# A change to a kernel

A Trainium2 kernel in Tile. Each change is traced through the code before it is run; then its result is given, and at the end why.

## The inputs

From the reference program:

~~~python
kernel_name = 'mk_gnn_ffn_d1_gnn_r8_0d09bc'
_drawn_inputs = setup_inputs
def setup_inputs(seed: int=0):
    np.random.seed(seed)
    _w = jnp.asarray
    def _rec_inputs():
        import jax
        import jax.numpy as jnp
        _gk = jax.random.key(seed)
        x = -0.000125 + 0.9999 * jax.random.normal(jax.random.fold_in(_gk, 1), (8192, 512), jnp.float32)
        src = jax.random.randint(jax.random.fold_in(_gk, 2), (131072,), 0, 8192, jnp.int32)
        dst = jax.random.randint(jax.random.fold_in(_gk, 3), (131072,), 0, 8192, jnp.int32)
        _o = jnp.argsort(dst, stable=True)
        src = src[_o]
        dst = dst[_o]
        edge_weight = jax.random.uniform(jax.random.fold_in(_gk, 12), (131072,), jnp.float32, 0.0, 0.999998)
        return (x, src, dst, edge_weight)
    x, src, dst, edge_weight = _rec_inputs()
    def _L0_gnn_setup():
        import jax, jax.numpy as jnp
        import numpy as np
        N_NODES = 8192
        N_EDGES = 65536
        FEAT_DIM = 512
        EMBED_DIM = 512
        key = jax.random.key(seed)
        k1, k2, k3, k4, k5 = jax.random.split(key, 5)
        x = jax.random.normal(k1, (N_NODES, FEAT_DIM), dtype=jnp.float32)
        limit = float(np.sqrt(6.0 / (EMBED_DIM + FEAT_DIM)))
        weight = jax.random.uniform(k2, (EMBED_DIM, FEAT_DIM), dtype=jnp.float32, minval=-limit, maxval=limit)
        row = jax.random.randint(k3, (N_EDGES,), 0, N_NODES, dtype=jnp.int64)
        col = jax.random.randint(k4, (N_EDGES,), 0, N_NODES, dtype=jnp.int64)
        vals = jax.random.uniform(k5, (N_EDGES,), dtype=jnp.float32)
        return {'x': x, 'weight': weight, 'row': row, 'col': col, 'vals': vals}
    _L0_gnn_all = _L0_gnn_setup()
    _L0_gnn_in = {k: v for k, v in _L0_gnn_all.items() if k in ('weight',)}
    del _L0_gnn_all
    def _L0_ffn_setup():
        import jax, jax.numpy as jnp
        import numpy as np
        MARK_AX = 0
        OP_MUL = 1
        OPCODE_BASE = 2
        ALU_LO, ALU_HI = (64, 80)
        AX_CARRY_LO, AX_CARRY_HI = (96, 112)
        OUTPUT_LO, OUTPUT_HI = (128, 144)
        NIB_A, NIB_B, RESULT, OP_START = (0, 1, 2, 3)
        GE_DIM = 160
        N_POS = 8
        N_LAYERS = 7
        OPCODE = 27
        def _decode_nibble(x16):
            return jnp.argmax(x16 > 0.5, axis=-1).astype(x16.dtype)
        key = jax.random.key(seed)
        k1, k2, k3 = jax.random.split(key, 3)
        x_bd = jax.random.uniform(k1, (4, 1024, 512), dtype=jnp.float32)
        W = jax.random.normal(k2, (N_LAYERS, GE_DIM, GE_DIM), dtype=jnp.float32) * 0.05
        b = jax.random.normal(k3, (N_LAYERS, GE_DIM), dtype=jnp.float32) * 0.01
        return {'x_bd': x_bd, 'W': W, 'b': b}
    _L0_ffn_all = _L0_ffn_setup()
    _L0_ffn_in = {k: v for k, v in _L0_ffn_all.items() if k in ('W', 'b')}
    del _L0_ffn_all
    return {'x': x, 'src': src, 'dst': dst, 'edge_weight': edge_weight, 'L0_gnn_weight': _L0_gnn_in['weight'], 'L0_ffn_W': _L0_ffn_in['W'], 'L0_ffn_b': _L0_ffn_in['b']}
def setup_inputs(seed=0):
    import zlib
    import numpy as np
    out = dict(_drawn_inputs(seed))
    spreads = {}
    factors = {}
    for name, (base, spread) in spreads.items():
        noise = np.random.default_rng([zlib.crc32(name.encode()), seed]).standard_normal(out[name].shape)
        drawn = base * np.exp(spread * noise) if base else spread * noise
        out[name] = jnp.asarray(drawn.astype(out[name].dtype))
    for name, factor in factors.items():
        out[name] = (out[name] * factor).astype(out[name].dtype)
    return out
~~~

## The kernel

This version passes the check below. Parts that the changes do not touch are left out, as marked.

~~~python
from contextlib import ExitStack
import concourse.bass as bass
import concourse.tile as tile
from concourse import mybir
from concourse.masks import make_identity
from concourse._compat import with_exitstack
F32 = mybir.dt.float32
BF16 = mybir.dt.bfloat16
I32 = mybir.dt.int32
I16 = mybir.dt.int16
AF = mybir.ActivationFunctionType
OP = mybir.AluOpType
AX = mybir.AxisListType
PSUM = bass.MemoryType.PSUM
DRAM = bass.MemoryType.DRAM
PE, DVE, ACT = mybir.EngineType.PE, mybir.EngineType.DVE, mybir.EngineType.Activation
EPS = 1e-5
ROUND = float(1 << 23)
MARK_AX, OP_MUL = 0, 1
OPVAL = 2 + 27
NIBBLES = 64
OUTPUT = 128
RESULT = 2
GE_IN = (0, 1, 3 + 27)
NPOS = 2
@with_exitstack
def tile_gnn_ffn(
    ctx: ExitStack,
    tc: tile.TileContext,
    x: bass.AP,
    src: bass.AP,
    dst: bass.AP,
    edge_weight: bass.AP,
    gnn_wT: bass.AP,
    ffn_wT: bass.AP,
    ffn_bT: bass.AP,
    out: bass.AP,
):
    nc = tc.nc
    P = 128
    N, D = x.shape
    E = src.shape[0]
    NB = N // P
    EC = E // P
    KD = D // P
    L, GE, _ = ffn_wT.shape
    GB = GE - P
    G = 4
    U, NG, SLOTS = 8, 4, 32
    GC, GQ, CAP, SUB = 8, 8, 40, 2
    GR = EC // GC
    NQ = GR // GQ
    CG = GC * GQ
    HALF = CAP // 2
    LOWS, DSTS, BITS = 8, 13, 10
    LOW = LOWS + DSTS
    FT = EC // NB + 1
    QA, CARRY = 7, 128
    TILES = (6, FT - 6)
    KEEPS = tuple(n * P // 2 for n in TILES)
    ROWS = (QA * GQ * HALF, CARRY + (NQ - QA) * GQ * HALF)
    NEEDS = (KEEPS[0] + CARRY, KEEPS[1])
    GS = 4
    STEP, SLOW, SHARE = 3, 4, 0.5
    assert E % P == 0 and D == 512 and NB == 64 and N <= 1 << DSTS and LOW + BITS <= 31
    assert N % (P * U) == 0 and GB * NG == P and all(NB * n % GS == 0 for n in TILES)
    ctx.enter_context(nc.allow_non_contiguous_dma(reason="small constants"))
    const = ctx.enter_context(tc.tile_pool(name="const", bufs=1))
    dram = ctx.enter_context(tc.tile_pool(name="dram", bufs=1, space=DRAM))
    h_rows = dram.tile([N, D], F32, name="h_rows")
    x1_rows = dram.tile([N, D], F32, name="x1_rows")
    def rows_of(ap, b, n):
        return ap[b * P : (b + n) * P, :].rearrange("(b p) d -> p b d", p=P)
    ident = const.tile([P, P], F32, name="ident")
    make_identity(nc, ident)
    ones = const.tile([P, P], F32, name="ones")
    nc.gpsimd.memset(ones, 1.0)
    eps = const.tile([P, 1], F32, name="eps")
    nc.gpsimd.memset(eps, EPS)
    lanes = const.tile([P, P], F32, name="lanes")
    nc.gpsimd.iota(lanes, pattern=[[1, P]], base=0, channel_multiplier=0,
                   allow_small_or_imprecise_dtypes=True)
    before = const.tile([P, P], F32, name="before")
    nc.gpsimd.iota(before, pattern=[[1, P]], base=0, channel_multiplier=-1,
                   allow_small_or_imprecise_dtypes=True)
    nc.vector.tensor_scalar(before, before, 0.0, None, op0=OP.is_gt)
    rev = const.tile([P, U, 64], F32, name="rev")
    nc.gpsimd.iota(rev, pattern=[[0, U * 4], [-1, 16]], base=16, channel_multiplier=0,
                   allow_small_or_imprecise_dtypes=True)
    steps = const.tile([P, U * NPOS, 16], F32, name="steps")
    nc.gpsimd.iota(steps, pattern=[[0, U * NPOS], [1, 16]], base=0, channel_multiplier=0,
                   allow_small_or_imprecise_dtypes=True)
    misfit = const.tile([1, 1], F32, name="misfit")
    flags = const.tile([1, 2], I32, name="flags")
    slots = const.tile([P, 2, U // 2, SLOTS], F32, name="slots")
    nc.gpsimd.iota(slots, pattern=[[0, U], [1, SLOTS]], base=0, channel_multiplier=0,
                   allow_small_or_imprecise_dtypes=True)
    vts = []
    for i in range(2):
        vt = const.tile([P, U * NPOS, GB], F32, name=f"vt{i}")
        nc.gpsimd.memset(vt, 0.0)
        vts.append(vt)
    at_dst = [const.tile([P, n], I32, name=f"at_dst{i}") for i, n in enumerate(KEEPS)]
    at_row = [const.tile([P, n], F32, name=f"at_row{i}") for i, n in enumerate(KEEPS)]
    at_w = [const.tile([P, n], F32, name=f"at_w{i}") for i, n in enumerate(KEEPS)]
    v_all = const.tile([P, NB * NPOS, 3], F32, name="v_all")
    over = const.tile([P, NB], F32, name="over")
    cols_all = const.tile([P, NB, 16 * NPOS], F32, name="cols_all")
    mine = const.tile([P, U // 2], F32, name="mine")
# ... lines 110 to 112 left out
    w_z = const.tile([P, L - 1, NG, P], F32, name="w_z")
    nc.gpsimd.memset(w_z, 0.0)
    AHEAD = 7
    pass_ctx = ExitStack()
    gp = pass_ctx.enter_context(tc.tile_pool(name="gp", bufs=6))
    mp = pass_ctx.enter_context(tc.tile_pool(name="mp", bufs=AHEAD + 2))
    ps_g = pass_ctx.enter_context(tc.tile_pool(name="ps_g", bufs=3, space=PSUM))
    ps_j = pass_ctx.enter_context(tc.tile_pool(name="ps_j", bufs=1, space=PSUM))
    main_ctx = ExitStack()
    xp1 = main_ctx.enter_context(tc.tile_pool(name="xp1", bufs=2))
    gw = xp1.tile([P, KD, D], F32, name="xg")
    nc.scalar.dma_start(gw, gnn_wT.rearrange("(k p) e -> p k e", p=P))
    w_a = const.tile([P, L, GE], F32, name="w_a")
    w_b = const.tile([P, L, GE], F32, name="w_b")
    w_in = const.tile([P, 1, GE], F32, name="w_in")
    wo_a = const.tile([P, 1, GB], F32, name="wo_a")
    wo_b = const.tile([P, 1, GB], F32, name="wo_b")
    b_a = const.tile([P, L], F32, name="b_a")
    b_b = const.tile([P, L], F32, name="b_b")
    b_out = const.tile([P, 1], F32, name="b_out")
    nc.gpsimd.memset(wo_a, 0.0)
    nc.gpsimd.memset(wo_b, 0.0)
    def rstd_of(pool, var_ap, n, name):
        r = pool.tile([P, n], F32, name=name)
        nc.scalar.activation(r, var_ap, AF.Sqrt, bias=eps)
        nc.vector.reciprocal(r, r)
        return r
    sort_ctx = ExitStack()
    ec = sort_ctx.enter_context(tc.tile_pool(name="ec", bufs=1))
    cells_a = ec.tile([P, max(ROWS)], F32, name="cells_a")
    cells_w = ec.tile([P, max(ROWS)], F32, name="cells_w")
    blk = ec.tile([P, NQ, GC, GQ], BF16, name="blk")
    val_a = ec.tile([P, NQ, GC, GQ], F32, name="val_a")
    val_w = ec.tile([P, NQ, GC, GQ], F32, name="val_w")
    each = ec.tile([P, NB, GQ], BF16, name="each")
    nc.gpsimd.iota(each, pattern=[[1, NB], [0, GQ]], base=0, channel_multiplier=0,
                   allow_small_or_imprecise_dtypes=True)
    lots = ec.tile([P, 2, HALF], BF16, name="lots")
    nc.gpsimd.iota(lots, pattern=[[1, 2], [2, HALF]], base=0, channel_multiplier=0,
                   allow_small_or_imprecise_dtypes=True)
    par = ec.tile([P, CG], F32, name="par")
    nc.gpsimd.iota(par.rearrange("p (a b) -> p a b", b=2), pattern=[[0, CG // 2], [1, 2]],
                   base=0, channel_multiplier=0, allow_small_or_imprecise_dtypes=True)
    above = ec.tile([P, P], BF16, name="above")
    nc.vector.tensor_copy(above, before)
    eye = ec.tile([P, P], BF16, name="eye")
    nc.vector.tensor_copy(eye, ident)
    nil = ec.tile([P, GQ * CAP], BF16, name="nil")
    nc.gpsimd.memset(nil, 0.0)
    found = ec.tile([1, 8], F32, name="found")
    good = ec.tile([1, 8], F32, name="good")
# ... lines 164 to 172 left out
    def spread_weights():
        nc.scalar.copy(wo_a[:, 0, 0:1], w_a[:, L - 1, RESULT : RESULT + 1])
        nc.scalar.copy(wo_b[:, 0, 0:1], w_b[:, L - 1, RESULT : RESULT + 1])
        for g in range(NG):
            gs = slice(GB * g, GB * (g + 1))
            nc.scalar.copy(w_z[gs, 1:, g, :], w_b[gs, 1 : L - 1, 0:P])
            nc.scalar.copy(w_z[GB * g : GB * g + 3, 0, g, :], w_in[GB * g : GB * g + 3, 0, 0:P])
    with tc.tile_pool(name="ld", bufs=1) as ld:
        src_i = ld.tile([P, EC], I32, name="src_i")
        dst_i = ld.tile([P, EC], I32, name="dst_i")
        w_f = ld.tile([P, EC], F32, name="w_f")
        low = ld.tile([P, EC], I32, name="low")
        nc.sync.dma_start(src_i, src.rearrange("(p t) -> p t", p=P))
        nc.sync.dma_start(dst_i, dst.rearrange("(p t) -> p t", p=P))
        nc.sync.dma_start(w_f, edge_weight.rearrange("(p t) -> p t", p=P))
        def by_chunk(ap):
            return ap.rearrange("p (c q g) -> p q c g", c=GC, q=NQ)
# ... lines 190 to 196 left out
        nc.vector.tensor_copy(val_w, by_chunk(w_f))
    def cut(n, parts):
        return [slice(n * i // parts, n * (i + 1) // parts) for i in range(parts)]
    def chunk(ck, ps_c, q, col, parts):
        hot = ck.tile([P, GC, NB, GQ], BF16, name="hot")
        for cs in cut(GC, parts):
            n = cs.stop - cs.start
            nc.vector.tensor_tensor(
# ... lines 205 to 208 left out
        p_base = ps_c.tile([P, NB, GQ], F32, name="p_base")
        for c in range(GC):
            nc.tensor.matmul(p_base, above, hot[:, c], start=(c == 0), stop=(c == GC - 1))
        cum = ck.tile([P, GC, NB, GQ], BF16, name="cum")
        nc.scalar.copy(cum[:, 0], p_base)
        yield STEP, 0
        for c in range(1, GC):
            nc.vector.tensor_tensor(cum[:, c], cum[:, c - 1], hot[:, c - 1], OP.add)
        for cs in cut(GC, parts):
            nc.vector.tensor_tensor(cum[:, cs], cum[:, cs], hot[:, cs], OP.mult)
        yield STEP, 2
        p_rank = ps_c.tile([P, GC, NB // GC, GQ], F32, name="p_rank")
# ... lines 221 to 225 left out
        rank = ck.tile([P, GC, GQ], F32, name="rank")
        nc.vector.tensor_reduce(rank, p_rank.rearrange("p c b g -> p c g b"), AX.X, OP.add)
        slot = ck.tile([P, CG, 1], BF16, name="slot")
        nc.vector.tensor_tensor(slot[:, :, 0], rank.rearrange("p c g -> p (c g)"), par, OP.add)
        at = ck.tile([P, CG, 2, HALF], BF16, name="at")
        ready = {}
        def prepare(c0):
# ... lines 233 to 235 left out
            n0 = c0 * GQ
            for cs in cut(n, max(1, parts * SUB // GC)):
                cs = slice(n0 + cs.start, n0 + cs.stop)
                m = cs.stop - cs.start
# ... lines 240 to 243 left out
            blocks = ck.tile([P, SUB, GQ, NB], F32, name="blocks", bufs=2)
            nc.scalar.copy(blocks, hot[:, c0 : c0 + SUB].rearrange("p c b g -> p c g b"))
            put = ck.tile([P, n, 2, 2, HALF], F32, name="put", bufs=2)
            for i, val in enumerate((val_a, val_w)):
                for cs in cut(SUB, min(parts, SUB)):
                    m = (cs.stop - cs.start) * GQ
                    v = val[:, q, c0 + cs.start : c0 + cs.stop, :].rearrange(
# ... lines 251 to 258 left out
        p_c = ps_c.tile([P, GQ, 2, HALF], F32, name="p_c")
# ... lines 260 to 262 left out
        for c0 in range(0, GC, SUB):
            blocks, put = ready.pop(c0)
            for k in range(SUB * GQ):
                c, g = divmod(k, GQ)
                last = c0 + SUB == GC and k == SUB * GQ - 1
                for h in range(2):
                    nc.tensor.matmul(p_c[h * NB : (h + 1) * NB, g], blocks[:, c, g, :], put[:, k, h],
                                     start=False, stop=last)
            prepare(c0 + 2 * SUB)
            if c0 + SUB < GC:
# ... lines 273 to 276 left out
    def squeeze(part, sq, ps_q, parts):
        ROW, KEEP, NEED = ROWS[part], KEEPS[part], NEEDS[part]
        word = sq.tile([P, ROW], I32, name="word", bufs=2)
        free = sq.tile([P, ROW], F32, name="w2", bufs=2)
        dist = sq.tile([P, ROW], F32, name="w2", bufs=2)
        far = sq.tile([P, ROW], I32, name="go")
        nc.vector.tensor_scalar(free, cells_a[:, :ROW], 0.0, None, op0=OP.is_equal)
        for cs in cut(ROW, parts):
            nc.vector.tensor_tensor_scan(
                dist[:, cs], free[:, cs], free[:, cs],
                dist[:, cs.start - 1 : cs.start] if cs.start else 0.0, op0=OP.add, op1=OP.max)
        empty = sq.tile([P, 2], F32, name="empty")
# ... lines 289 to 295 left out
        p_n = ps_q.tile([1, 2, P], F32, name="p_n", bufs=1)
        for i in range(2):
            nc.tensor.matmul(p_n[:, i, :], empty[:, i : i + 1], ident, start=True, stop=True)
        nc.vector.tensor_scalar(free, free, -1.0, 1.0, op0=OP.mult, op1=OP.add)
        for cs in cut(ROW, parts):
            nc.vector.tensor_tensor(dist[:, cs], dist[:, cs], free[:, cs], OP.mult)
        nc.vector.tensor_copy(word, cells_a[:, :ROW])
        yield SLOW, SHARE
        nc.vector.tensor_copy(far, dist)
        for cs in cut(ROW, parts):
            nc.vector.scalar_tensor_tensor(word[:, cs], far[:, cs], LOW, word[:, cs],
                                           op0=OP.logical_shift_left, op1=OP.bitwise_or)
# ... lines 308 to 325 left out
        for bit in range(LOW, LOW + BITS):
# ... lines 327 to 329 left out
            go = sq.tile([P, ROW], I32, name="go")
            nc.vector.tensor_scalar(go[:, : m + s], word[:, : m + s], 31 - bit, 31,
                                    op0=OP.logical_shift_left, op1=OP.arith_shift_right)
            stay = sq.tile([P, ROW], I32, name="word", bufs=2)
            w2 = sq.tile([P, ROW], F32, name="w2", bufs=2)
            nc.scalar.copy(w2[:, :n], wt[:, :n])
            for cs in cut(n, parts):
                nc.vector.scalar_tensor_tensor(stay[:, cs], go[:, cs], -1, word[:, cs],
                                               op0=OP.bitwise_xor, op1=OP.bitwise_and)
            yield SLOW, SHARE
            for to, of in ((stay, word), (w2, wt)):
                for cs in cut(m, parts):
                    ds = slice(cs.start + s, cs.stop + s)
                    nc.vector.copy_predicated(to[:, cs], go[:, ds], of[:, ds])
            word, wt = stay, w2
            yield SLOW, SHARE
        FULL, REST = divmod(KEEP, P)
        WIDE = KEEP + REST
        fld = sq.tile([P, max(ROWS)], I32, name="go")[:, :NEED]
        row_f = sq.tile([P, WIDE], F32, name="row_f")
        dst_f = sq.tile([P, WIDE], F32, name="dst_f")
        w_c = sq.tile([P, WIDE], F32, name="w_c")
# ... lines 352 to 355 left out
        nc.vector.tensor_scalar(row_f[:, :KEEP], fld[:, :KEEP], -1.0, None, op0=OP.add)
        fld = sq.tile([P, max(ROWS)], I32, name="go")[:, :NEED]
        nc.vector.tensor_scalar(fld[:, :KEEP], word[:, :KEEP], LOWS, (1 << DSTS) - 1,
                                op0=OP.logical_shift_right, op1=OP.bitwise_and)
        nc.vector.tensor_copy(dst_f[:, :KEEP], fld[:, :KEEP])
        if REST:
            for f in (row_f, dst_f, w_c):
                nc.vector.tensor_copy(f[:, KEEP:], f[:, KEEP - REST : KEEP])
        if part == 0:
            nc.vector.tensor_scalar(fld[:, KEEP:], word[:, KEEP:NEED], (1 << LOW) - 1, None,
                                    op0=OP.bitwise_and)
            nc.vector.tensor_copy(cells_a[:, :CARRY], fld[:, KEEP:])
            nc.vector.tensor_copy(cells_w[:, :CARRY], wt[:, KEEP:NEED])
        yield SLOW, SHARE
        for f, to in ((dst_f, at_dst[part]), (row_f, at_row[part]), (w_c, at_w[part])):
            for k0 in range(0, WIDE // P, 4):
                ks = range(k0, min(k0 + 4, WIDE // P))
                p_f = ps_q.tile([P, 4, P], F32, name="p_f")
                for k in ks:
                    nc.tensor.transpose(p_f[:, k - k0, :], f[:, k * P : (k + 1) * P], ident)
                n = min(FULL, k0 + 4) - k0
                nc.scalar.copy(to[:, k0 * P : (k0 + n) * P],
                               p_f[:, :n].rearrange("p k b -> p (k b)"))
                if FULL in ks:
                    for h in range(2):
                        hs = slice(h * NB, (h + 1) * NB)
                        nc.scalar.copy(to[hs, FULL * P :], p_f[hs, FULL - k0, hs])
            yield SLOW, SHARE
    def order(part):
        qs, col, fine = (range(QA), 0, 1) if part == 0 else (range(QA, NQ), CARRY, GC)
        with tc.tile_pool(name="ck", bufs=1) as ck, \
                tc.tile_pool(name="ps_c", bufs=1, space=PSUM) as ps_c:
            for q in qs:
                yield from chunk(ck, ps_c, q, col, fine)
                col += GQ * HALF
        with tc.tile_pool(name="sq", bufs=1) as sq, \
                tc.tile_pool(name="ps_q", bufs=2, space=PSUM) as ps_q:
            yield from squeeze(part, sq, ps_q, fine)
    def project():
        pairs, parts = {}, {}
        def load(b0):
            if b0 < NB:
                t = gp.tile([P, GS, D], F32, name="g")
                nc.sync.dma_start(t[:, 0:2], rows_of(x, b0, 2))
                pairs[b0] = t
        def scale(b0):
            t = pairs[b0]
            mv = mp.tile([P, 2, 2], F32, name="mv_h", bufs=2)
            for j in range(2):
                st = mp.tile([P, 6], F32, name="st_h", bufs=2)
                nc.vector.bn_stats(st, t[:, j])
                nc.vector.bn_aggr(mv[:, j, :], st)
            rstd = rstd_of(mp, mv[:, :, 1], 2, "rstd_h")
            nmr = mp.tile([P, 2], F32, name="nmr_h", bufs=2)
            nc.vector.scalar_tensor_tensor(nmr, mv[:, :, 0], -1.0, rstd, op0=OP.mult, op1=OP.mult)
            for j in range(2):
                nc.scalar.activation(t[:, 2 + j], t[:, j], AF.Identity, bias=nmr[:, j : j + 1],
                                     scale=rstd[:, j : j + 1])
        def turn(b):
            t = pairs[b - b % 2]
            if b % 2 == 0:
                parts[b] = gp.tile([P, GS, D], F32, name="g")
            p_t = ps_g.tile([P, D], F32, name="p_g")
            for k in range(KD):
                nc.tensor.transpose(p_t[:, k * P : (k + 1) * P],
                                    t[:, 2 + b % 2, k * P : (k + 1) * P], ident)
            nc.scalar.copy(parts[b - b % 2][:, b % 2], p_t)
        load(0)
        load(2)
        scale(0)
        turn(0)
        for b in range(NB):
            if b % 2 == 0 and b + 2 < NB:
                scale(b + 2)
            if b + 1 < NB:
                turn(b + 1)
            if b % 2 == 1:
                load(b + 3)
            t = parts[b - b % 2]
            p_h = ps_g.tile([P, D], F32, name="p_g")
            for k in range(KD):
                nc.tensor.matmul(p_h, t[:, b % 2, k * P : (k + 1) * P], gw[:, k, :],
                                 start=(k == 0), stop=(k == KD - 1))
            nc.scalar.copy(t[:, 2 + b % 2], p_h)
            if b % 2:
                nc.sync.dma_start(rows_of(h_rows, b - 1, 2), t[:, 2:4])
                del pairs[b - 1], parts[b - 1]
            yield
    NBUF = [NB * n // GS for n in TILES]
    hots = {}
    p_j = ps_j.tile([1, 2, GS], F32, name="p_j")
    def places(n):
        part, n = (0, n) if n < NBUF[0] else (1, n - NBUF[0])
        at = []
        for t in range(n * GS, (n + 1) * GS):
            b, k = divmod(t, TILES[part])
            at.append(k // 2 * P + k % 2 * NB + b)
        return part, at
    def rows_for(n):
        g = gp.tile([P, GS, D], F32, name="g")
        part, at = places(n)
        for k, i in enumerate(at):
            nc.gpsimd.indirect_dma_start(
                out=g[:, k, :], out_offset=None, in_=h_rows,
                in_offset=bass.IndirectOffsetOnAxis(ap=at_dst[part][:, i : i + 1], axis=0))
        return g
    def hots_for(n):
        if n >= sum(NBUF):
            return
        hot = mp.tile([P, GS, P], F32, name="hot")
        part, at = places(n)
        for k, i in enumerate(at):
            nc.vector.tensor_scalar(hot[:, k, :], lanes, at_row[part][:, i : i + 1],
                                    at_w[part][:, i : i + 1], op0=OP.is_equal, op1=OP.mult)
        hots[n] = hot
    man_ctx = ExitStack()
    man_ctx.enter_context(tc.manual_schedule(engines={PE, DVE, ACT}))
    first, second, heads = order(0), order(1), project()
    LEAD = 2
    due, early = LEAD, 0
    for b, _ in enumerate(heads):
        while first and due <= b + 1:
            step = next(first, None)
            if step is None:
                first = None
            else:
                due += step[1]
        if first is None and early < AHEAD:
            hots_for(early)
            early += 1
    assert first is None
    for n in range(early, AHEAD):
        hots_for(n)
    spread_weights()
    quads = [slice(GB * g, GB * (g + 1)) for g in range(NG)]
    def layers(fp, ps_a, ps_s, v, T):
        ha = hb = None
        for i in range(L - 1):
            p_b = ps_s.tile([P, T], F32, name="p_b")
            p_a = ps_a.tile([P, NG, T], F32, name="p_a")
            last_hb, last_ha = hb, ha
            hb = fp.tile([P, T], F32, name="hb")
            ha = fp.tile([P, NG, T], F32, name="ha")
            def evict_b():
                nc.vector.tensor_scalar(hb, p_b, b_b[:, i : i + 1], 0.0, op0=OP.add, op1=OP.max)
            def evict_a():
                nc.scalar.activation(ha, p_a, AF.Relu, bias=b_a[:, i : i + 1])
            if i == 0:
                for g in range(NG):
                    r = slice(GB * g, GB * g + 3)
                    nc.tensor.matmul(p_b[quads[g], :], w_in[r, 0, P:GE], v[r, :], start=True,
                                     stop=True)
                evict_b()
                for g in range(NG):
                    nc.tensor.matmul(p_a[:, g, :], w_z[:, 0, g, :], v, start=True, stop=True)
                evict_a()
                yield
                continue
            for g in range(NG):
                nc.tensor.matmul(p_b[quads[g], :], w_b[quads[g], i, P:GE], last_hb[quads[g], :],
                                 start=True, stop=False)
            for g in range(NG):
                nc.tensor.matmul(p_b[quads[g], :], w_a[:, i, P:GE], last_ha[:, g, :],
                                 start=False, stop=True)
            evict_b()
            fa, fh = p_a.rearrange("p g t -> p (g t)"), last_ha.rearrange("p g t -> p (g t)")
            for c in range(0, NG * T, 512):
                cs = slice(c, min(c + 512, NG * T))
                nc.tensor.matmul(fa[:, cs], w_a[:, i, 0:P], fh[:, cs], start=True, stop=False)
            for g in range(NG):
                nc.tensor.matmul(p_a[:, g, :], w_z[:, i, g, :], last_hb, start=False,
                                 stop=((g + 1) * T % 512 == 0 or g == NG - 1))
            evict_a()
            yield
        p_r = ps_s.tile([P, T], F32, name="p_b")
        for g in range(NG):
            nc.tensor.matmul(p_r[quads[g], :], wo_b[quads[g], 0, :], hb[quads[g], :],
                             start=True, stop=False)
        for g in range(NG):
            nc.tensor.matmul(p_r[quads[g], :], wo_a[:, 0, :], ha[:, g, :], start=False, stop=True)
        rr = fp.tile([P, T], F32, name="rr", bufs=1)
        nc.vector.tensor_copy(rr, p_r)
        yield rr
    def one_hot(fp, p_t, rows, n):
        res = fp.tile([P, n, 1], F32, name="res")[:rows]
        nc.vector.tensor_scalar(res[:, :, 0], p_t, b_out[:rows], 0.0, op0=OP.add, op1=OP.max)
        nc.vector.tensor_scalar(res, res, 15.0, ROUND, op0=OP.min, op1=OP.add)
        nc.vector.tensor_scalar(res, res, -ROUND, None, op0=OP.add)
        add = fp.tile([P, n, 16], F32, name="add", bufs=1)[:rows]
        nc.vector.tensor_tensor(add, steps[:rows, :n, :], res.to_broadcast([rows, n, 16]),
                                OP.is_equal)
        return add
    def ffn(fp, ps_a, ps_s, u, b0, n, xu, mv, early=False):
        us, Q = slice(b0, b0 + n), n // 2
        T = Q * SLOTS
        rstd = rstd_of(fp, mv[:, :, 1], n, "rstd_f")
        nmr = fp.tile([P, n], F32, name="nmr_f")
        nc.vector.scalar_tensor_tensor(nmr, mv[:, :, 0], -1.0, rstd, op0=OP.mult, op1=OP.mult)
        up = fp.tile([P, n], F32, name="up_f")
        nc.vector.tensor_scalar(up, rstd, 1.0, None, op0=OP.add)
        yield
        ln = fp.tile([P, n, P], F32, name="ln", bufs=1)
# ... lines 558 to 562 left out
        both = fp.tile([P, n], F32, name="both")
        mask = fp.tile([P, n], F32, name="mask")
        slot = fp.tile([P, n], F32, name="slot")
        nc.vector.tensor_tensor(both, ln[:, :, MARK_AX], ln[:, :, OP_MUL], OP.min)
        nc.vector.tensor_scalar(mask, both, 0.5, None, op0=OP.is_ge)
        p_k = ps_s.tile([P, n], F32, name="p_v")
        nc.tensor.matmul(p_k, before, mask, start=True, stop=True)
        hit = fp.tile([P, n, 64], F32, name="hit", bufs=1)
        nib = fp.tile([P, 2, n, NPOS], F32, name="nib", bufs=1)
        rest = fp.tile([P, 2, n, NPOS], F32, name="rest", bufs=1)
# ... lines 573 to 591 left out
        pick = fp.tile([P, 2, Q, SLOTS], F32, name="pick")
# ... lines 593 to 596 left out
        p_v = ps_s.tile([P, Q, SLOTS], F32, name="p_v")
# ... lines 598 to 602 left out
        v = fp.tile([P, T], F32, name="v", bufs=1)
        nc.vector.tensor_copy(v, p_v.rearrange("p q s -> p (q s)"))
        yield
        p_k = ps_s.tile([P, 2, P], F32, name="p_v")
        for h in range(2):
            nc.tensor.transpose(p_k[:T, h, :], pick[:, h].rearrange("p q s -> p (q s)"), ident)
        back = fp.tile([P, 2, P], F32, name="back")
        nc.scalar.copy(back[:T], p_k[:T])
        left = list(range(n))
        def settle(k):
            for j in left[:k]:
                nc.scalar.activation(xu[:, j, :], xu[:, j, :], AF.Identity,
                                     bias=nmr[:, j : j + 1], scale=up[:, j : j + 1])
            del left[:k]
        end = OUTPUT + 16 * NPOS
        rr = None
        for rr in layers(fp, ps_a, ps_s, v, T):
            if rr is None:
                if left:
                    settle(n // 4)
                    if early and not left:
                        nc.sync.dma_start(rows_of(out, b0, n)[:, :, end:], xu[:, :, end:])
                yield
        assert not left
        yield
        p_t = ps_s.tile([P, NG, GB], F32, name="p_v")
        nc.tensor.transpose(p_t[:T].rearrange("p g f -> p (g f)"), rr, ident)
        add = one_hot(fp, p_t[:T, :, 0], T, NG)
        apart = fp.tile([P, 2, Q, 16 * NPOS], F32, name="apart", bufs=1)
# ... lines 632 to 638 left out
        p_o = ps_s.tile([P, 2, Q, 16 * NPOS], F32, name="p_v")
# ... lines 640 to 643 left out
        colq = cols.rearrange("p (q h) c -> p h q c", h=2)
        for h in range(2):
            nc.vector.scalar_tensor_tensor(colq[:, h], p_o[:, h], 2.0, colq[:, h], op0=OP.mult,
                                           op1=OP.add)
        if early:
            nc.sync.dma_start(rows_of(out, b0, n)[:, :, :end], xu[:, :, :end])
        else:
            nc.sync.dma_start(rows_of(out, b0, n), xu)
        nc.vector.tensor_copy(cols_all[:, us, :], cols)
        yield
    def again():
        T = U // 2 * P
        with tc.tile_pool(name="fa", bufs=1) as fa, tc.tile_pool(
            name="ps_fa", bufs=1, space=PSUM
        ) as ps_a, tc.tile_pool(name="ps_fs", bufs=1, space=PSUM) as ps_s:
            for u in range(NB // U):
                us = slice(u * U, (u + 1) * U)
                vt = vts[u % 2]
                nc.vector.tensor_copy(vt[:, :, 0:3],
                                      v_all[:, u * U * NPOS : (u + 1) * U * NPOS, :])
                vk = vt.rearrange("p (k g) f -> p k (g f)", g=NG)
                p_v = ps_s.tile([P, NG, P], F32, name="p_v")
                for k in range(NG):
                    nc.tensor.transpose(p_v[:, k, :], vk[:, k, :], ident)
                v = fa.tile([P, T], F32, name="v")
                nc.vector.tensor_copy(v, p_v)
                rr = None
                for rr in layers(fa, ps_a, ps_s, v, T):
                    pass
                p_t = ps_s.tile([P, NG, P], F32, name="p_v")
                for k in range(NG):
                    nc.tensor.transpose(p_t[:, k, :], rr[:, k * P : (k + 1) * P], ident)
                add = one_hot(fa, p_t.rearrange("p k (g f) -> p (k g) f", g=NG)[:, :, 0], P, U * NPOS)
                addv = add.rearrange("p (j s) i -> p j (s i)", s=NPOS)
                nc.vector.tensor_tensor(
                    addv, addv, over[:, us].rearrange("p (j o) -> p j o", o=1).to_broadcast(
                        [P, U, 16 * NPOS]), OP.mult)
                cols = cols_all[:, us, :]
                nc.vector.scalar_tensor_tensor(cols, addv, 2.0, cols, op0=OP.mult, op1=OP.add)
                nc.sync.dma_start(rows_of(out, u * U, U)[:, :, OUTPUT : OUTPUT + 16 * NPOS], cols)
    def fetch(gp, dst_ap, row_ap, w_ap):
        g = gp.tile([P, D], F32, name="g1")
        nc.gpsimd.indirect_dma_start(
            out=g, out_offset=None, in_=h_rows,
            in_offset=bass.IndirectOffsetOnAxis(ap=dst_ap, axis=0))
        hot = gp.tile([P, P], F32, name="hot1")
        nc.vector.tensor_scalar(hot, lanes, row_ap, w_ap, op0=OP.is_equal, op1=OP.mult)
        return hot, g
    def stats(fp, xj, mvj):
        st6 = fp.tile([P, 6], F32, name="st6")
        nc.vector.bn_stats(st6, xj)
        nc.vector.bn_aggr(mvj, st6)
    def blocks_of(part):
        for b in range(NB):
            p_g = ps_g.tile([P, D], F32, name="p_g")
            for k in range(TILES[part]):
                m, i = divmod(b * TILES[part] + k, GS)
                if i == 0:
                    n = m + part * NBUF[0]
                    hots_for(n + AHEAD)
                    hot, g = hots.pop(n), rows_for(n)
                    nc.tensor.matmul(p_j[:, part, :], hot[:, GS - 1, :].bitcast(BF16)[:, 1:2],
                                     g.rearrange("p k d -> p (k d)").bitcast(BF16).rearrange(
                                         "p (k d) -> p k d", k=GS)[:, :, 1],
                                     start=(m == 0), stop=(m == NBUF[part] - 1))
                nc.tensor.matmul(p_g, hot[:, i, :], g[:, i, :], start=(k == 0),
                                 stop=(k == TILES[part] - 1))
                yield b, k, p_g
    def begin():
        AFTER = 2
        late_at, due = (NBUF[0] - AHEAD) * GS - 1, 0
        def load(b0):
            t = xp1.tile([P, G, D], F32, name="xg")
            nc.sync.dma_start(t, rows_of(x, b0, G))
            return t
        def add(b, p_g):
            xg = xs[b // G]
            nc.vector.tensor_add(xg[:, b % G, :], xg[:, b % G, :], p_g)
            if b % 2:
                h = b % G
                nc.sync.dma_start(rows_of(x1_rows, b - 1, 2), xg[:, h - 1 : h + 1, :])
        xs, last = {0: load(0)}, None
        for b, k, p_g in blocks_of(0):
            t = b * TILES[0] + k
            if k == AFTER and b % G == 0 and b + G < NB:
                xs[b // G + 1] = load(b + G)
            if k == AFTER and last:
                add(*last)
            if k == TILES[0] - 1:
                last = (b, p_g)
            if t == due:
                due += next(second, (NB * FT,))[0]
            if t == late_at:
                for _ in second:
                    pass
        return lambda: add(*last)
    def evenly():
        AFTER = 3
        units = [(b, U) for b in range(0, NB - U, U)] + [(NB - U, U // 2), (NB - U // 2, U // 2)]
        unit_of = {b0 + j: (u, j) for u, (b0, n) in enumerate(units) for j in range(n)}
        with tc.tile_pool(name="xp", bufs=3) as xp, tc.tile_pool(name="fp", bufs=2) as fp, \
                tc.tile_pool(name="ps_a", bufs=1, space=PSUM) as ps_a, \
                tc.tile_pool(name="ps_s", bufs=1, space=PSUM) as ps_s:
            def load(u):
                if u < len(units):
                    b0, n = units[u]
                    xus[u] = xp.tile([P, n, D], F32, name="xu")
                    mvs[u] = fp.tile([P, n, 2], F32, name="mv_f")
                    for j in range(0, n, G):
                        nc.sync.dma_start(xus[u][:, j : j + G, :], rows_of(x1_rows, b0 + j, G))
            def block(b, p_g):
                u, j = unit_of[b]
                xj = xus[u][:, j, :]
                nc.vector.tensor_add(xj, xj, p_g)
                stats(fp, xj, mvs[u][:, j, :])
                if j == units[u][1] - 1:
                    works.append(ffn(fp, ps_a, ps_s, u, *units[u], xus.pop(u), mvs.pop(u),
                                     early=(u == len(units) - 1)))
            def step():
                if works and next(works[0], works) is works:
                    works.pop(0)
            xus, mvs, works, last = {}, {}, [], None
            load(0)
            for b, k, p_g in blocks_of(1):
                u, j = unit_of[b]
                if k == AFTER:
                    if j == 0:
                        load(u + 1)
                    if last:
                        block(*last)
                if k == TILES[1] - 1:
                    last = (b, p_g)
                every = 5 if units[u][1] == U else 2
                if (j * TILES[1] + k) % every == every - 1:
                    step()
            block(*last)
            while works:
                step()
    rest = begin()
    sort_ctx.close()
    rest()
    main_ctx.close()
    def anyhow():
        REC, NCH, AHEAD, LOADED = 3, 4, 1, 8
        CW = EC // NCH
        MT = EC + NB
        recs = dram.tile([P * MT, REC], I32, name="recs")
        rec_rows = recs.rearrange("(p t) r -> p (t r)", p=P)
        offs = const.tile([1, MT], I32, name="offs")
        with tc.tile_pool(name="gs", bufs=1) as gs, tc.tile_pool(name="rk", bufs=3) as rk, \
                tc.tile_pool(name="ps_sort", bufs=1, space=PSUM) as ps_sort:
            rec = gs.tile([P, EC, REC], I32, name="rec")
            blk = gs.tile([P, EC], BF16, name="blk_g")
            pos = gs.tile([P, EC], F32, name="pos")
            base = gs.tile([P, NB], F32, name="base")
            zeros = gs.tile([P, max(CW, NB)], BF16, name="zeros")
            src_i = gs.tile([P, EC], I32, name="src_g")
            dst_i = gs.tile([P, EC], I32, name="dst_g")
            w_f = gs.tile([P, EC], F32, name="w_g")
            nc.sync.dma_start(src_i, src.rearrange("(p t) -> p t", p=P))
            nc.sync.dma_start(dst_i, dst.rearrange("(p t) -> p t", p=P))
            nc.sync.dma_start(w_f, edge_weight.rearrange("(p t) -> p t", p=P))
            zrow = gs.tile([P, 1, MT // 4], I32, name="zrow")
            nc.gpsimd.memset(zrow, 0)
            nc.scalar.dma_start(rec_rows.rearrange("p (q k) -> p q k", q=4 * REC),
                                zrow.to_broadcast([P, 4 * REC, MT // 4]))
            nc.gpsimd.memset(zeros, 0.0)
            nc.gpsimd.memset(pos, 0.0)
            nc.vector.tensor_scalar(rec[:, :, 0], src_i, 7, None, op0=OP.logical_shift_right)
            nc.vector.tensor_copy(blk, rec[:, :, 0])
            nc.vector.tensor_scalar(src_i, src_i, P - 1, None, op0=OP.bitwise_and)
            nc.gpsimd.tensor_copy(rec[:, :, 0].bitcast(F32), src_i)
            nc.gpsimd.tensor_copy(rec[:, :, 1], w_f.bitcast(I32))
            nc.gpsimd.tensor_copy(rec[:, :, 2], dst_i)
            cnt = gs.tile([P, NB], F32, name="cnt")
            same = gs.tile([P, EC], BF16, name="same")
# ... lines 820 to 822 left out
            p_pre = ps_sort.tile([P, 2, NB], F32, name="p_pre")
            nc.tensor.matmul(p_pre[:, 0, :], before, cnt, start=True, stop=True)
            nc.tensor.matmul(p_pre[:, 1, :], ones, cnt, start=True, stop=True)
            nt_i = gs.tile([P, NB], I32, name="nt_i")
            nt = gs.tile([P, NB], F32, name="nt")
            end = gs.tile([P, NB], F32, name="end")
            first = gs.tile([P, NB], F32, name="first")
# ... lines 830 to 836 left out
            tiles_f = gs.tile([NB, MT], F32, name="tiles_f")
            nc.gpsimd.iota(tiles_f, pattern=[[1, MT]], base=0, channel_multiplier=0,
                           allow_small_or_imprecise_dtypes=True)
            p_end = ps_sort.tile([NB, 1], F32, name="p_end")
            nc.tensor.matmul(p_end, end[0:1, :], ones[0:1, 0:1], start=True, stop=True)
            end_c = gs.tile([NB, 1], F32, name="end_c")
            nc.vector.tensor_copy(end_c, p_end)
            nc.vector.tensor_scalar(tiles_f, tiles_f, end_c, None, op0=OP.is_ge)
            for c in range(0, MT, 512):
                n = min(512, MT - c)
                p_off = ps_sort.tile([1, 512], F32, name="p_off")
# ... lines 848 to 851 left out
            for c in range(NCH):
                cs = slice(c * CW, (c + 1) * CW)
                for b in range(NB):
                    m = rk.tile([P, CW], I16, name="m")
                    nc.vector.tensor_scalar(m, blk[:, cs], float(b), None, op0=OP.is_equal)
                    sc = rk.tile([P, CW], F32, name="sc")
# ... lines 858 to 862 left out
                place = rk.tile([P, CW], I32, name="place", bufs=1)
                lo = rk.tile([P, CW], I32, name="lo", bufs=1)
                at = rk.tile([P, CW], I32, name="at", bufs=2)
# ... lines 866 to 876 left out
        with tc.tile_pool(name="big", bufs=1) as big:
            xa = big.tile([P, NB, D], F32, name="xa")
            xf = xa.rearrange("p b d -> p (b d)")
            for b in range(0, NB, G):
                nc.sync.dma_start(xa[:, b : b + G, :], rows_of(x, b, G))
            with tc.tile_pool(name="st", bufs=2) as st, tc.tile_pool(name="gp", bufs=2) as gp, \
                    tc.tile_pool(name="ps_g", bufs=4, space=PSUM) as ps_g, \
                    tc.manual_schedule(engines={DVE}):
                SW = MT // 8
                sums, parts = {}, {}
                def apart(t):
                    c, t1 = divmod(t, SW)
                    if t1 == 0:
                        parts[c] = st.tile([P, SW, REC], I32, name="srt")
                        nc.sync.dma_start(parts[c].rearrange("p t r -> p (t r)"),
                                          rec_rows[:, c * SW * REC : (c + 1) * SW * REC])
                    srt = parts[c]
                    hot, g = fetch(gp, srt[:, t1, 2:3], srt[:, t1, 0:1].bitcast(F32),
                                   srt[:, t1, 1:2].bitcast(F32))
                    sums[t] = ps_g.tile([P, D], F32, name="p_g")
                    nc.tensor.matmul(sums[t], hot, g, start=True, stop=True)
                for t in range(AHEAD):
                    apart(t)
                for t in range(MT):
                    if t + AHEAD < MT:
                        apart(t + AHEAD)
                    if t % LOADED == 0:
                        _, offsets = nc.values_load_multi_w_load_instructions(
                            offs[0:1, t : t + LOADED], engines=[DVE], min_val=0,
                            max_val=(NB - 1) * D,
                            skip_runtime_bounds_check_because="clamped where they are worked out")
                    o = offsets[t % LOADED]
                    nc.vector.tensor_add(xf[:, bass.ds(o, D)], xf[:, bass.ds(o, D)], sums.pop(t))
            for b in range(0, NB, G):
                nc.sync.dma_start(rows_of(x1_rows, b, G), xa[:, b : b + G, :])
        with tc.tile_pool(name="fp", bufs=1) as fp, tc.tile_pool(
            name="ps_fa", bufs=1, space=PSUM
        ) as ps_a, tc.tile_pool(name="ps_fs", bufs=1, space=PSUM) as ps_s:
            for u in range(NB // U):
                xu = fp.tile([P, U, D], F32, name="xu")
                nc.sync.dma_start(xu, rows_of(x1_rows, u * U, U))
                mv = fp.tile([P, U, 2], F32, name="mv_f")
                for j in range(U):
# ... lines 920 to 922 left out
    evenly()
    man_ctx.close()
    pass_ctx.close()
    with tc.tile_pool(name="ov", bufs=1) as ov, tc.tile_pool(name="ps_o", bufs=1, space=PSUM) as ps_o:
        most = ov.tile([P, 1], F32, name="most")
        nc.vector.tensor_reduce(most, over, AX.X, OP.max)
        p_m = ps_o.tile([1, 1], F32, name="p_m")
# ... lines 930 to 938 left out
def kernel(x, src, dst, edge_weight, L0_gnn_weight, L0_ffn_W, L0_ffn_b):
# ... lines 940 to 953 left out
    for name, a in given.items():
        a = np.ascontiguousarray(a)
        arrays[f"in_{name}_dram"] = a
        args.append(nc.dram_tensor(f"in_{name}_dram", a.shape, mybir.dt.from_np(a.dtype),
                                   kind="ExternalInput").ap())
    o = nc.dram_tensor("out_0_dram", given["x"].shape, F32, kind="ExternalOutput").ap()
# ... lines 960 to 964 left out
~~~

## The check

Each version is built for the chip and then run in the instruction-level simulator with its race detector on. The run must end, and the outputs must be finite and agree with the reference within bounds. A version can fail by a data race, a semaphore race, a deadlock, NaN or inf, wrong values, a read of memory that it has not written, or a refusal by the build. The simulator fills memory that was never written with NaN and refuses most reads of bytes that still belong to an earlier tile. Tile gives a tile its slot at its first write; tiles of one tag take their slots in the order in which the code first writes them, while other ready work may be reordered; a deadlock over slots is found when the kernel is built.

## Change 1, to the kernel above

~~~diff
--- before.py
+++ after.py
@@ -14,6 +14,7 @@
 PSUM = bass.MemoryType.PSUM
 DRAM = bass.MemoryType.DRAM
 PE, DVE, ACT = mybir.EngineType.PE, mybir.EngineType.DVE, mybir.EngineType.Activation
+SP = mybir.EngineType.SP
 EPS = 1e-5
 ROUND = float(1 << 23)
 MARK_AX, OP_MUL = 0, 1
@@ -437,9 +438,10 @@
                 nc.tensor.matmul(p_h, t[:, b % 2, k * P : (k + 1) * P], gw[:, k, :],
                                  start=(k == 0), stop=(k == KD - 1))
             nc.scalar.copy(t[:, 2 + b % 2], p_h)
-            if b % 2:
+            if b >= NB - 2:
+                nc.sync.dma_start(rows_of(h_rows, b, 1), t[:, 2 + b % 2 : 3 + b % 2])
+            elif b % 2:
                 nc.sync.dma_start(rows_of(h_rows, b - 1, 2), t[:, 2:4])
-                del pairs[b - 1], parts[b - 1]
             yield
     NBUF = [NB * n // GS for n in TILES]
     hots = {}
@@ -469,7 +471,7 @@
                                     at_w[part][:, i : i + 1], op0=OP.is_equal, op1=OP.mult)
         hots[n] = hot
     man_ctx = ExitStack()
-    man_ctx.enter_context(tc.manual_schedule(engines={PE, DVE, ACT}))
+    man_ctx.enter_context(tc.manual_schedule(engines={PE, DVE, ACT, SP}))
     first, second, heads = order(0), order(1), project()
     LEAD = 2
     due, early = LEAD, 0
~~~

### Trace

1. Hunks.
 - Hunk 1 adds the name `SP = mybir.EngineType.SP`.
 - Hunk 2 changes the store in `project()`: blocks 62 and 63 go out singly, earlier pairs as before, and `del pairs[b - 1], parts[b - 1]` is gone. It touches gp tag "g" (6 slots) and `h_rows`.
 - Hunk 3 adds SP to `manual_schedule`. It touches the order of every `nc.sync.dma_start` between that line and `man_ctx.close()`, so those of `project`, `begin`, `ffn`, `evenly`, and any in the partly omitted `anyhow`.

2. Hunk 2, indices. For b = 1, 3, ..., 61, `elif b % 2` stores b-1 and b from `t[:, 2:4]`, covering rows of blocks 0 to 61. At b = 62, `t[:, 2 + b % 2 : 3 + b % 2]` is `t[:, 2:3]`; at b = 63 it is `t[:, 3:4]`. Each is [128, 1, 512], equal to `rows_of(h_rows, b, 1)`. All 64 blocks are written once. At b = 62 the DMA reads plane 2, which `nc.scalar.copy(t[:, 2 + b % 2], p_h)` wrote just before; at b = 63 ACT writes plane 3, disjoint bytes. The gathers use `in_=h_rows`, a tracked tile, so the extra store is one more tracked dependency. Closed.

3. Does the missing `del` hold slots? `begin` keeps every tile in `xs` without a `del`, over a pool with two buffers, and releases come from the accessors, not from Python references. The dictionary entries for pairs are keyed by distinct even b, so no stale lookup occurs either. Closed.

4. Hunk 3 in `project`: SP now issues in code order. Can a load wait for a store that sits behind it? First writes of "g": pairs 0, pairs 2, parts 0, parts 2 (b = 1), pairs 4 (b = 1), parts 4 (b = 3): six slots. The seventh is `load(6)` at b = 3, needing the slot of pairs 0, last read by `turn(1)` at b = 0. Next, parts 6 at b = 5 takes pairs 2's slot, last read by `turn(3)` at b = 2. Then `load(8)` at b = 5 takes parts 0's slot, whose last access is the store at b = 1, earlier on SP. The middle trips repeat this distance, and `load` stops at `b0 < NB`. No cycle here.

5. Hunk 3 in `begin`: `xp1` has `bufs=2`, with `gw` and the `xs` tiles all named "xg". First writes in order: gw in slot A, xs[0] in slot B by `{0: load(0)}`. At b = 0, k = 2, `xs[b // G + 1] = load(b + G)` makes xs[1], in slot A once gw's last matmul in `project` is finished; that lies earlier on PE.

6. Next trips at k = AFTER = 2: b = 1 runs `add(0)`; b = 2 runs `add(1)` and stores `rows_of(x1_rows, 0, 2)`; b = 3 runs `add(2)`. At b = 4 both conditions hold. The code writes
 `if k == AFTER and b % G == 0 and b + G < NB: xs[b // G + 1] = load(b + G)`
 ahead of
 `if k == AFTER and last: add(*last)`.
 So xs[2] is loaded first, and its first write, `nc.sync.dma_start(t, rows_of(x, b0, G))`, needs slot B, still held by xs[0].

7. Who still has to access xs[0]? `add(3, p_g)` uses `xs[3 // 4]` = xs[0]: a DVE `tensor_add` on plane 3, then, because 3 is odd, `nc.sync.dma_start(rows_of(x1_rows, 2, 2), xg[:, 2:4, :])`. Both are written after the load of xs[2]. The release of xs[0] depends on all its accessors, this store included.

8. Could the store pass the load? Both are on `nc.sync`. Without SP in the set, ready work could be reordered: the store could be placed ahead while the load waited for its slot. With `engines={PE, DVE, ACT, SP}`, SP keeps code order, so the load of block 8 stands ahead of the store of blocks 2 and 3. The load waits for slot B, slot B waits for the store, and the store waits behind the load. No second issuer carries the store, and no third "xg" slot exists. If gw did not share the tag, xs[0] and xs[1] would still occupy both slots and the same cycle would close.

9. Remaining places: in `evenly`, `load(u + 1)` uses `xp` with three buffers and `ffn` stores unit u after `layers`; some lines of `ffn` are left out. It comes later than the cycle of step 8 and does not change it. `anyhow` is partly left out and not needed. The Trainium skill does not say anything on slot order; the argument rests on the code's order and slot counts.

10. Weighing: the single-block stores are sound. The in-order SP queue meets a certain cycle at b = 4 of `begin`, independent of timing. Forecast: a deadlock over the "xg" slots, found when the kernel is built.

Verdict before the run: it deadlocks (chance of passing: 4 in 100).

### Result

The version deadlocked.

~~~text
DeadlockException: Deadlock detected!
Tile xg_3478 (needed by I-3479, InstDMACopy from kernel.py::719) is waiting for a slot of tag 'xg' (without tag= or offset=, a tile's tag is its name) of pool 'xp1' (bufs=2); all of that tag's slots are held by xg_3073, xg_3113.
Tile blocks_4018 (needed by I-4019, InstTensorCopy from kernel.py::246) is waiting for a slot of tag 'blocks' (without tag= or offset=, a tile's tag is its name) of pool 'ck' (bufs=2); all of that tag's slots are held by blocks_3961, blocks_3970.
Tile g_4397 (needed by I-4400, InstDMACopy from kernel.py::460) is waiting for a slot of tag 'g' (without tag= or offset=, a tile's tag is its name) of pool 'gp' (bufs=6); all of that tag's slots are held by g_4030, g_4095, g_4152, g_4233, g_4272, g_4306.
If the tiles on a line above must be live at the same time, raise bufs= for their tag or give some of them another tag.
  line 962, in kernel: with tile.TileContext(nc) as tc:
~~~

## Trying a fix

Steps 6 to 8 already found it: xg_3478 is the load of block 8, and xg_3073 and xg_3113 are xs[0] and xs[1] in the two slots. A repair can issue `add(*last)` before that load; the `blocks` and `g` waits likely follow from the stall.

~~~diff
--- before.py
+++ after.py
@@ -728,8 +728,8 @@
         for b, k, p_g in blocks_of(0):
             t = b * TILES[0] + k
+            if k == AFTER and last:
+                add(*last)
             if k == AFTER and b % G == 0 and b + G < NB:
                 xs[b // G + 1] = load(b + G)
-            if k == AFTER and last:
-                add(*last)
             if k == TILES[0] - 1:
                 last = (b, p_g)
~~~

At b = 4 the store of blocks 2 and 3 now precedes the load that needs its slot, and each later group repeats this. No tile or buffer is added. The remaining risk is `evenly`: `load(3)` needs the store of unit 0's `ffn` within the 17 steps of unit 1. The printed yields put it at step 10; left-out lines may add some, likely fewer than eight. Chance of passing: 85 in 100.

The patched version passed the check.

The run confirms that the patch cures the deadlock for the check; the patched version was not run on a chip. `SP` and the single-block stores stay. The swap adds no wait to the load, since it needed that store's slot anyway. The forecast's "likely fewer than eight" guessed at left-out lines of `ffn`; the run shows no deadlock in `evenly`, but counts no yields. No other printed place needs mending.

## Why change 1 failed

The rule is that an engine in `manual_schedule` keeps code order, so a load that waits for a slot must not stand ahead of the store, on the same engine, that frees it. That slots are given at first write is stated in the check; the code order is read from `manual_schedule` and borne out by the swap that passed. Before the change `SP` was outside the set, so the ready store could be placed first.

On a chip. The build stops while the instructions are being ordered, so no program exists and nothing reaches a chip.

The trace in hindsight. Steps 5 to 8 decided it, and they hold. Step 9 is inexact on one point that decides nothing: for the last unit, `early=True` makes `ffn` store the columns from `end` on between layer steps, not after `layers`. Step 1 is wrong to list `anyhow`, which decides nothing either: that function is only defined between `manual_schedule` and `man_ctx.close()`, and no printed line there calls it, so nothing printed puts its DMAs under hunk 3. The 'g' line in the message does not contradict step 4, since `rows_for` also draws from that tag. The patched version settles the open doubt of step 9 for the check: with `SP` still listed, neither `evenly` nor the single-block stores fails it.

To carry over. When an engine is added to a `manual_schedule` set, check for each tag whether an instruction on that engine that must wait for a recycled slot is written ahead of work on the same engine that the release of that slot needs, directly or through other engines. Here the instruction was a load and the work was a store.
